# A change to a kernel

A Trainium2 kernel in raw Bass. Each change is traced through the code before it is run; then its result is given, and at the end why.

## The inputs

From the reference program:

~~~python
kernel_name = 'mk_prb_d1_jaxref_r4_476f96'
~~~

The reference program's inputs, by name, type and shape:

~~~text
L0_attn_u: float32 [1, 2048, 512]
L0_attn_in_proj_w: float32 [2320, 512]
L0_attn_conv_w: float32 [1280, 4]
L0_attn_conv_b: float32 [1280]
L0_attn_dt_bias: float32 [16]
L0_attn_A_log: float32 [16]
L0_attn_D_skip: float32 [16]
L0_attn_norm_w: float32 [1024]
L0_attn_out_proj_w: float32 [512, 1024]
L0_ffn_w_gate_router: float32 [8, 512]
L0_ffn_w_gate_proj: float32 [8, 192, 512]
L0_ffn_w_up_proj: float32 [8, 192, 512]
L0_ffn_w_down_proj: float32 [8, 512, 192]
~~~

## The kernel

This version passes the check below. Parts that the changes do not touch are left out, as marked.

~~~python
from contextlib import ExitStack
import concourse.bass as bass
from concourse import mybir
ALU = mybir.AluOpType
ACT = mybir.ActivationFunctionType
AX = mybir.AxisListType
F32 = mybir.dt.float32
F32R = mybir.dt.float32r
BF16 = mybir.dt.bfloat16
U32 = mybir.dt.uint32
I32 = mybir.dt.int32
SIZES = {F32: 4, F32R: 4, BF16: 2, U32: 4, I32: 4}
P = 128
TOKENS, D = 2048, 512
KD = D // P
INNER, STATE, HEADS, HD, TAPS = 1024, 128, 16, 64, 4
XB = INNER // P
CB = XB + 2
E, F = 8, 192
FH = F // 2
T = TOKENS // P
G = T // 2
GT = 2 * P
C = HEADS + E
HALO = TAPS - 1
J = 2 * T + E - 1
ROW = {}
for _name, _n in (("rank", E), ("full", T), ("before", E * E), ("tile", J)):
    ROW[_name] = slice(sum(s.stop - s.start for s in ROW.values()), sum(s.stop - s.start for s in ROW.values()) + _n)
ROW_N = max(s.stop for s in ROW.values())
EPS = 1e-5
BIG = 1.0e30
CR = 1
GU, DW = KD * 2 * F, 2 * D
SLOT = 2 * GU + 2 * DW
PAIRS = ((True, 0), (True, 1), (True, 2), (False, 0), (True, 3), (True, 4), (False, 1), (False, 2), (False, 3))
NP = len(PAIRS)
NX, NZ = CB // 2, XB // 2
TAKEN = ((0, 1, 2, 3), (4, 5, 6, 7, 8))
ON_POOL = (3, 5, 7, 8)
RING = 8
class Area:
    def __init__(self, nc, start, end):
        self.nc, self.at, self.end = nc, start, end
    def __call__(self, name, shape, dt=F32):
        size = SIZES[dt]
        for n in shape[1:]:
            size *= n
        at, self.at = self.at, self.at + (size + 31) // 32 * 32
        assert self.at <= self.end, (name, self.at, self.end)
        return self.nc.alloc_sbuf_tensor_at(name, shape, dt, offset=at)
class Chain:
    def __init__(self, eng, semaphore):
        self.eng, self.semaphore, self.n = eng, semaphore, 0
    def after(self):
        if self.n:
            self.eng.wait_ge(self.semaphore, self.n)
    def step(self, ins):
        ins.then_inc(self.semaphore, 1)
        self.n += 1
def need(eng, semaphore, n):
    if n > 0:
        eng.wait_ge(semaphore, n)
def static(i, *values):
    return isinstance(i, int) and i in values
def bank_of(g, n):
    if g == 0:
        return n % 2
    return ((1, 0, 1, 0, 1, 1, 0, 1, 0) if g < G - 1 else (1, 0, 1, 0, 0, 1, 0, 1, 0))[n]
def low_before(n):
    return sum((k in ON_POOL) == (n in ON_POOL) for k in range(n))
def block(nc, x, w_in, w_dtr, w_out, conv_w_in, conv_b_in, dt_bias, a_log, d_skip_in, norm_w_in, w_gu, w_down, ident_in,
          tri_in, row_in, tok_in, sel_in, tab_in, out):
    with ExitStack() as ctx:
        def sem(name):
            return ctx.enter_context(nc.semaphore(name))
        def dram(name, shape):
            return nc.dram_tensor(name, shape, F32, kind="Internal").ap()
        xn_d = dram("xn_d", (TOKENS + P, D))
        cs_d = dram("cs_d", (T, HEADS, P))
        tab_d = dram("tab_d", (P * J, 2))
        start = (nc.sbuf_base + 63) // 32 * 32
        top = nc.sbuf_usable_end // 32 * 32
        sb = Area(nc, start, top)
        ident = sb("ident", [P, P])
        tri = sb("tri", [P, P])
        cs_tok = sb("cs_tok", [P, RING, HEADS])
        dt_tok = sb("dt_tok", [P, RING, HEADS])
        conv_w, conv_b = sb("conv_w", [P, CB, TAPS]), sb("conv_b", [P, CB])
        d_skip, norm_w = sb("d_skip", [P, XB]), sb("norm_w", [P, XB])
        ones, nhalf = sb("ones", [P, 1]), sb("nhalf", [P, 2])
        wrs = sb("wrs", [P, KD, 2 * C], F32R)
        lg = sb("lg", [P, T, C])
        row = sb("row", [P, ROW_N])
        tokc = sb("tokc", [P, T])
        bias_bc = sb("bias_bc", [P, HEADS])
        a_bc = sb("a_bc", [P, HEADS])
        sel = sb("sel", [2 * C, C])
# ... lines 99 to 105 left out
        rt = sb("rt", [2 * C, GT])
        tab = sb("tab", [P, J, 2])
        eidx = sb("eidx", [1, J], I32)
        packed = sb("packed", [1, (J - 3) // 2], I32)
        pairs = sb("pairs", [P, 2 * T, 2])
# ... lines 111 to 135 left out
        for i in range(2):
            xin.append(Area(nc, sb.at, top)(f"xin{i}", [P, 2, D]))
            xl.append(sb(f"xl{i}", [P, KD, GT], F32R))
            xh.append(sb(f"xh{i}", [P, KD, GT], F32R))
        second = sb.at
        xs.append(sb("xs1", [P, CB, GT]))
        zs_at = sb.at
        zs.append(sb("zs1", [P, XB, GT]))
        xfirst = [Area(nc, ysq_at, top)("xfirst0", [P, 2, D]), Area(nc, y_at, top)("xfirst1", [P, 2, D])]
        wr_raw = Area(nc, xdd_at, top)("wr_raw", [P, KD, C])
        rs = Area(nc, left, left + (second - left) // 2)
        e8 = [rs(f"rt8_{i}", [P, T, E]) for i in range(5)]
        t1 = [rs(f"rt1_{i}", [P, T]) for i in range(6)]
        gt = rs("gt", [P, E, T])
        tiles, base, end = (rs(n, [P, E]) for n in ("tiles", "base", "end"))
        slots = rs("slots", [P, 2 * T])
        slot_u, hi_u, lo_u = (rs(n, [P, 2 * T], U32) for n in ("slot_u", "hi_u", "lo_u"))
        hi_f, lo_f = rs("hi_f", [P, 2 * T]), rs("lo_f", [P, 2 * T])
        stri_b, ones_b = rs("stri_b", [P, P], BF16), rs("ones_b", [P, P], BF16)
        picks = rs("picks", [P, T + 1, E], BF16)
        ecmp = rs("ecmp", [1, J, E])
        ef = rs("ef", [1, J + 1])
        pf = rs("pf", [1, (J - 3) // 2])
        es = Area(nc, left, second)
        xgl = [es(f"xgl{i}", [P, KD, P], F32R) for i in range(2)]
        th, hg, h = (es(n, [P, F]) for n in ("th", "hg", "h"))
        es = Area(nc, left + (second - left) // 2, second)
        xg = [es(f"xg{i}", [P, D]) for i in range(2)]
        xgh = [es(f"xgh{i}", [P, KD, P], F32R) for i in range(2)]
        es = Area(nc, zs_at, sb.at)
        hh = [es(f"hh{i}", [FH, 2, P], F32R) for i in range(2)]
        hl = [es(f"hl{i}", [FH, 2, P], F32R) for i in range(2)]
        yo = [es(f"yo{i}", [P, D]) for i in range(2)]
        with ExitStack() as scan_banks:
            def pb(name, shape):
                return scan_banks.enter_context(nc.psum_tensor(name, shape, F32))
# ... lines 172 to 176 left out
        with ExitStack() as expert_banks:
            def pb(name, shape):
                return expert_banks.enter_context(nc.psum_tensor(name, shape, F32))
# ... lines 180 to 182 left out
            phs = pb("phs", [P, 2, 2, P])
        ph = [phs[0:FH, i, :, :] for i in range(2)]
        pk_b, pk_cum, pk_cb = pk[:, 0:P], pk[:, P:P + 2 * HEADS], pk[:, 2 * P:3 * P]
        pk_ss, pk_rows = pk[:, P + 2 * HEADS:P + 2 * HEADS + 1], pk[0:2 * HEADS, 3 * P:4 * P]
        rows_sb = rt[0:2 * HEADS, 0:P]
        x_in = [sem(f"x_in{i}") for i in range(2)]
        wr_in, ident_in_s, c_in, dt_in, tri_in_s = sem("wr_in"), sem("ident_in"), sem("c_in"), sem("dt_in"), sem("tri_in")
        sel_in_s, row_in_s, wo_in = sem("sel_in"), sem("row_in"), sem("wo_in")
        w_raw = [sem(f"w_raw{n}") for n in range(NP)]
        pad_out, tab_set = sem("pad_out"), sem("tab_set")
        zero_done, nh_done = sem("zero_done"), sem("nh_done")
        prep = sem("prep")
        bn_done, ln_d, ln_p, veps_done = sem("bn_done"), sem("ln_d"), sem("ln_p"), sem("veps_done")
        rstdx_done, xn_done = sem("rstdx_done"), sem("xn_done")
        xn_out = [sem(f"xn_out{i}") for i in range(2)]
        turned, xh_done, xl_done = sem("turned"), sem("xh_done"), sem("xl_done")
        wr_hi, wr_done = sem("wr_hi"), sem("wr_done")
        r_done, rt_done, j_done, lg_done = sem("r_done"), sem("rt_done"), sem("j_done"), sem("lg_done")
        soft, neg_done, ex_done, dt_done, da_done = sem("soft"), sem("neg_done"), sem("ex_done"), sem("dt_done"), sem("da_done")
# ... lines 202 to 204 left out
        w_hi, w_lo_d, w_lo_p, wo_done = sem("w_hi"), sem("w_lo_d"), sem("w_lo_p"), sem("wo_done")
        in_full, inx_free, inz_free, tz_done = sem("in_full"), sem("inx_free"), sem("inz_free"), sem("tz_done")
        halo, tap, ctap, txd, xs_done = sem("halo"), sem("tap"), sem("ctap"), sem("txd"), sem("xs_done")
        bc_in = [sem(f"bc_in{i}") for i in range(2)]
        e2_in, res_in = sem("e2_in"), sem("res_in")
# ... lines 210 to 217 left out
        route_sem, e1, b1, picks_done, pos_done, pos_read = (sem("route"), sem("e1"), sem("b1"), sem("picks_done"),
                                                             sem("pos_done"), sem("pos_read"))
        pairs_done, eidx_done, tab_put, tab_in_s = sem("pairs_done"), sem("eidx_done"), sem("tab_put"), sem("tab_loaded")
        ew_in = [sem(f"ew_in{e}") for e in range(E)]
        ew_hi, gu_lo_done, d_lo_done = sem("ew_hi"), sem("gu_lo"), sem("d_lo")
        xg_in = [sem(f"xg_in{i}") for i in range(2)]
        gtr, x_hi, x_lo, gu = sem("gtr"), sem("x_hi"), sem("x_lo"), sem("gu")
        th_done, hg_done, h_done, htr = sem("th_done"), sem("hg_done"), sem("h_done"), sem("htr")
        h_hi, h_lo, down, y_done = sem("h_hi"), sem("h_lo"), sem("down"), sem("y_done")
        y_out = [sem(f"y_out{i}") for i in range(2)]
        x_g = x.rearrange("(q t p) d -> q p t d", p=P, t=2)
        xn_g = xn_d[0:TOKENS, :].rearrange("(q t p) d -> q p t d", p=P, t=2)
        x_t = x.rearrange("(t p) d -> t p d", p=P)
        out_t = out[0:TOKENS, :].rearrange("(t p) d -> t p d", p=P)
        cs_rows = cs_d.rearrange("(g t) h l -> g (t h) l", t=2)
        def x_of(q):
            return xfirst[q] if q < 2 else xin[q % 2]
        def columns(n):
            convolved, i = PAIRS[n]
            at = (2 * i + (0 if convolved else CB)) * P
            return slice(at, at + 2 * P)
        def slot_part(e, at, n, rows=P):
            return ew[0:rows, e, at:at + n]
        def gu_hi(e):
            return slot_part(e, 0, GU)
        def gu_lo(e):
            return slot_part(e, GU, GU)
        def d_hi(e):
            return slot_part(e, 2 * GU, DW, FH)
        def d_lo(e):
            return slot_part(e, 2 * GU + DW, DW, FH)
        def heads(vec, c):
            return vec[c][:, :].rearrange("p (a b) -> p b a", a=2).unsqueeze(3).broadcast_to([P, XB, 2, HD])
        def by_twos(eng, body, first):
            with eng.Fori((first - 1) // 2, (J - 3) // 2) as i:
                body(i * 2 + 1, 1, i)
                body(i * 2 + 2, 0, i + 1)
            for j in range(J - 2, J):
                body(j, j % 2, j // 2)
        def sync(sp):
            def load_x(q):
                need(sp, in_full, NP * (q - 1))
                sp.dma_start(x_of(q)[:, :, :], x_g[q]).then_inc(x_in[q % 2], 16)
            def load_w(n):
                sp.dma_start(w_as_read[:, n, 1, :, :], w_in[:, :, columns(n)]).then_inc(w_raw[n], 16)
            def store_xn(q):
                sp.wait_ge(xn_done, 2 * q + 2)
                sp.dma_start(xn_g[q], x_of(q)[:, :, :]).then_inc(xn_out[q % 2], 16)
            def store_rows(q):
                sp.wait_ge(rows_copied, q + 1)
                sp.dma_start(cs_rows[q], rows_sb).then_inc(cs_out, 16)
            def load_decays(t):
                sp.wait_ge(cs_out, 16 * (t // 2 + 1))
                need(sp, ydiag, 2 * (t - 1))
                sp.dma_start(m[t % 2][:, :, :], cs_d[t].unsqueeze(0).broadcast_to([P, HEADS, P])).then_inc(bc_in[t % 2], 16)
            def load_decays2(t):
                need(sp, yadd, t)
                for half in range(2):
                    sp.dma_start(e2[half * HD:(half + 1) * HD, :, :],
                                 cs_d[t][half * XB:(half + 1) * XB, :].unsqueeze(0).broadcast_to([HD, XB, P])
                                 ).then_inc(e2_in, 16)
            def load_res(t):
                need(sp, o_done, t)
                sp.dma_start(res[:, :], x_t[t]).then_inc(res_in, 16)
            def store(t):
                sp.wait_ge(o_done, t + 1)
                sp.dma_start(out_t[t], o[:, :]).then_inc(o_out, 16)
# ... lines 285 to 293 left out
            load_x(1)
            sp.dma_start(sel[:, :], sel_in).then_inc(sel_in_s, 16)
            sp.dma_start(bias_bc[:, :], dt_bias.broadcast_to([P, HEADS])).then_inc(dt_in, 16)
            sp.dma_start(a_bc[:, :], a_log.broadcast_to([P, HEADS])).then_inc(dt_in, 16)
            load_w(3)
            load_w(4)
            sp.dma_start(tri[:, :], tri_in).then_inc(tri_in_s, 16)
            for n in range(5, NP):
                load_w(n)
            store_xn(0)
            store_xn(1)
            sp.dma_start(wo[:, :, :], w_out).then_inc(wo_in, 16)
            sp.dma_start(row[:, :], row_in.broadcast_to([P, ROW_N])).then_inc(row_in_s, 16)
            sp.dma_start(tokc[:, :], tok_in).then_inc(row_in_s, 16)
            store_rows(0)
            load_decays(0)
# ... lines 310 to 316 left out
                    load_decays(t + 1)
                if t:
                    load_decays2(t)
                    store(t - 1)
                    load_res(t)
                if c == 0 and g + 2 < G:
                    store_xn(g + 2)
                if c == 0 and g + 1 < G:
                    store_rows(g + 1)
            sp.wait_ge(ydiag, 2 * T)
            load_expert(sp, 5)
            sp.wait_ge(ss, T)
            load_expert(sp, 6)
            load_expert(sp, 7)
            store(T - 1)
            sp.wait_ge(o_out, 16 * T)
        def load_expert(eng, e):
            eng.dma_start(gu_lo(e).bitcast(F32), w_gu[e].rearrange("p k n -> p (k n)")).then_inc(ew_in[e], 16)
            eng.dma_start(d_lo(e).bitcast(F32), w_down[e].rearrange("p k n -> p (k n)")).then_inc(ew_in[e], 16)
        def gpsimd(pool):
            norm = Chain(pool, ln_p)
            def weight_low(n):
                pool.wait_ge(w_hi, n + 1)
                pool.tensor_tensor(whl[:, n, 1, :, :], w_as_read[:, n, 1, :, :], whl[:, n, 0, :, :].bitcast(F32),
                                   ALU.subtract).then_inc(w_lo_p, 1)
            def layer_norm(q):
# ... lines 343 to 348 left out
                norm.after()
                norm.step(pool.tensor_scalar(mean[:, :], mean[:, :], 0.5, None, ALU.mult))
                norm.step(pool.tensor_scalar(dif[:, :], dif[:, :], 0.5, None, ALU.mult))
                norm.step(pool.tensor_scalar(veps[:, :], veps[:, :], 1.0 / D, EPS, ALU.mult, ALU.add))
                norm.after()
# ... lines 354 to 363 left out
            pool.memset(nhalf[:, :], -0.5).then_inc(nh_done, 1)
            pool.memset(o[:, :], 0.0).then_inc(zero_done, 1)
            pool.wait_ge(nh_done, 1)
            pool.wait_ge(veps_done, 1)
            pool.tensor_tensor(rstdx[:, :], veps[:, :], nhalf[:, :], ALU.pow).then_inc(rstdx_done, 1)
            layer_norm(1)
            for n in ON_POOL:
                weight_low(n)
            pool.wait_ge(zero_done, 1)
            pool.dma_start(xn_d[TOKENS:TOKENS + P, :], o[:, :]).then_inc(pad_out, 16)
            pool.dma_start(out[TOKENS:TOKENS + P, :], o[:, :]).then_inc(pad_out, 16)
            pool.dma_start(tab_d, tab_in).then_inc(tab_set, 16)
            def sums(t):
                pool.wait_ge(ysqd, t + 1)
                pool.tensor_tensor(ysq[:, 0:4, :], ysq[:, 0:4, :], ysq[:, 4:8, :], ALU.add).then_inc(tree, 1)
                pool.wait_ge(tree, t * 3 + 1)
                pool.tensor_tensor(ysq[:, 0:2, :], ysq[:, 0:2, :], ysq[:, 2:4, :], ALU.add).then_inc(tree, 1)
                pool.wait_ge(tree, t * 3 + 2)
                pool.tensor_tensor(ysq[:, 0:1, :], ysq[:, 0:1, :], ysq[:, 1:2, :], ALU.add).then_inc(tree, 1)
            def factor(t):
                pool.wait_ge(var_done, t + 1)
                need(pool, o_done, t)
                pool.tensor_tensor(rstd[:, :], var[:, :], nhalf[:, 0:1], ALU.pow).then_inc(rstd_done, 1)
            def put(first, last):
                pool.wait_ge(pairs_done, 3)
                pool.wait_ge(tab_set, 16)
                for n in range(first, last):
                    pool.indirect_dma_start(tab_d, bass.IndirectOffsetOnAxis(ap=slot_row[:, n:n + 1], axis=0),
                                            pairs[:, n, :], None).then_inc(tab_put, 16)
            for t in range(T):
                g, c = t // 2, t % 2
# ... lines 395 to 413 left out
                elif t == T - 2:
                    put(26, 32)
                    pool.wait_ge(tab_put, 16 * 2 * T)
                    pool.dma_start(tab[:, :, :], tab_d.rearrange("(p j) c -> p j c", p=P)).then_inc(tab_in_s, 16)
                if t == T - 1:
                    break
# ... lines 420 to 432 left out
            def gather(j):
                if j >= 2:
                    pool.wait_ge(gtr, j - 1 + CR)
                pool.indirect_dma_start(xg[j % 2][:, :], None, xn_d,
                                        bass.IndirectOffsetOnAxis(ap=tab[:, j, 0:1].bitcast(U32), axis=0)
                                        ).then_inc(xg_in[j % 2], 16)
            def add_rows(j):
                pool.wait_ge(y_done, j + 1 + CR)
                if j == 0:
                    pool.wait_ge(o_out, 16 * T)
                else:
                    pool.wait_ge(y_out[(j - 1) % 2], 16 * ((j - 1) // 2 + 1))
                pool.indirect_dma_start(out, bass.IndirectOffsetOnAxis(ap=tab[:, j, 0:1].bitcast(U32), axis=0),
                                        yo[j % 2][:, :], None, compute_op=ALU.add).then_inc(y_out[j % 2], 16)
            pool.wait_ge(tab_in_s, 16)
            pool.wait_ge(pad_out, 32)
            pool.wait_ge(in_full, NP * G)
            for i in range(2):
                pool.wait_ge(xn_out[i], 16 * (G // 2))
            gather(0)
            gather(1)
            sums(T - 1)
            factor(T - 1)
            gather(2)
            for j in range(J + 1):
# ... lines 458 to 461 left out
            for i in range(2):
                pool.wait_ge(y_out[i], 16 * ((J + 1 - i) // 2))
        def expert_high(act, e):
            act.wait_ge(ew_in[e], 32)
            act.copy(gu_hi(e), gu_lo(e).bitcast(F32)).then_inc(ew_hi, 1)
            act.copy(d_hi(e), d_lo(e).bitcast(F32)).then_inc(ew_hi, 1)
        def expert_low(dve, e):
            dve.wait_ge(ew_hi, 2 * e + 1)
            dve.tensor_tensor(gu_lo(e), gu_lo(e).bitcast(F32), gu_hi(e).bitcast(F32), ALU.subtract
                              ).then_inc(gu_lo_done, 1)
            dve.wait_ge(ew_hi, 2 * e + 2)
            dve.tensor_tensor(d_lo(e), d_lo(e).bitcast(F32), d_hi(e).bitcast(F32), ALU.subtract).then_inc(d_lo_done, 1)
        def turned_half(q, half):
            if q < 2:
                return (pxb, py)[q][half][:, :, :].rearrange("p (k a) l -> p k (a l)", k=2)
            return pi[half][:, :, :]
        def router_out(q):
            if q < 2:
                return po[0:2 * C, 0:GT], po[:, GT:GT + 2 * C]
            return pi[0][0:2 * C, 0, :], pi[0][:, 1, 0:2 * C]
        def of_ring(ring, q):
            at = 2 * q % RING
            return ring[:, at:at + 2, :]
        def scalar(act):
            def weight_high(n):
                act.wait_ge(w_raw[n], 16)
                act.copy(whl[:, n, 0, :, :], w_as_read[:, n, 1, :, :]).then_inc(w_hi, 1)
            def group_high(q):
                for half in range(2):
                    act.wait_ge(turned, 2 * q + half + 1)
                    act.copy(xh[q % 2][:, 2 * half:2 * half + 2, :], turned_half(q, half)).then_inc(xh_done, 1)
            def router_rows(q):
                act.wait_ge(r_done, q + 1)
                need(act, j_done, q)
                if q >= 2:
                    act.wait_ge(cs_out, 16 * q)
                act.copy(rt[:, :], router_out(q)[0]).then_inc(rt_done, 1)
            def scores(q):
                act.wait_ge(j_done, q + 1)
                act.copy(lg[:, 2 * q:2 * q + 2, :].rearrange("p t c -> p (t c)"), router_out(q)[1]).then_inc(lg_done, 1)
            def step_exp(q):
                act.wait_ge(neg_done, q + 1)
                act.activation(ex[:, :, :], ex[:, :, :], ACT.Exp).then_inc(ex_done, 1)
            def stage(g, n):
                par = g % 2
                bank = pi[bank_of(g, n)]
                convolved, i = PAIRS[n]
                act.wait_ge(in_full, g * NP + n + 1)
                if convolved:
                    if i == 0:
# ... lines 512 to 522 left out
                if n and convolved:
                    act.wait_ge(ctap, g * (3 * CB) + 6 * i + 6)
                    if i >= 2 or g:
                        act.wait_ge(xs_done, g * NX + i - 1)
                    act.activation(tx[i % 2][:, :, :], xs[par][:, 2 * i:2 * i + 2, :], ACT.Tanh).then_inc(txd, 1)
            def decay_factors(t):
                c = t % 2
                act.wait_ge(dsub, t + 1)
                need(act, cdec, t - 1)
                act.activation(dec[c][:, :], dec[c][:, :], ACT.Exp)
                act.activation(cd[c][:, :], m[c][:, :, P - 1], ACT.Exp).then_inc(dec_done, 1)
                act.wait_ge(dec_done, t + 1)
            def kernel_part(t, part, parts):
                c = t % 2
                for hd in range(HEADS * part // parts, HEADS * (part + 1) // parts):
                    act.activation(m[c][:, hd, :], m[c][:, hd, :], ACT.Relu, bias=cs_tok[:, t % RING, hd:hd + 1],
                                   scale=-1.0).then_inc(seg, 1)
                if part == parts - 1:
                    act.wait_ge(seg, t * HEADS + HEADS)
                    act.activation(m[c][:, :, :], m[c][:, :, :], ACT.Exp, scale=-1.0).then_inc(me, 1)
# ... lines 543 to 592 left out
            for t in range(T):
# ... lines 594 to 600 left out
                if t == T - 2:
                    act.wait_ge(in_full, NP * G)
                    for e in range(3):
                        load_expert(act, e)
                    act.wait_ge(ctap, 3 * CB * G)
                    load_expert(act, 3)
                for n in taken[:1]:
# ... lines 608 to 644 left out
            def high(j, par):
                act.wait_ge(gtr, j + 1 + CR)
                act.copy(xgh[par][:, :, :], px[par][:, :, :]).then_inc(x_hi, 1)
            def result(j, par, r):
                act.wait_ge(down, j + 1 + CR)
                if not static(j, 0, 1):
                    act.wait_ge(y_out[par], r * 16)
                act.activation(yo[par][:, :], pd[par][:, :], ACT.Copy,
                               scale=tab[:, bass.ds(j, 1), 1:2].rearrange("p j c -> p (j c)")).then_inc(y_done, 1)
            def body(j, par, r):
                act.wait_ge(gu, j + 1)
                act.wait_ge(hg_done, j + CR)
                act.activation(th[:, :], pg[par][:, 0:F], ACT.Tanh, scale=0.5).then_inc(th_done, 1)
                if not static(j, J - 2, J - 1):
                    high(j + 2, par)
                if not static(j, 0):
                    result(j - 1, 1 - par, r - 1 + par)
                act.wait_ge(htr, j + 1)
                act.copy(hh[par][:, :, :], ph[par]).then_inc(h_hi, 1)
# ... lines 664 to 672 left out
        def vector(dve):
# ... lines 674 to 676 left out
            def statistics(q):
                dve.wait_ge(x_in[q % 2], 16 * (q // 2 + 1))
                need(dve, xn_done, 2 * (q - 1))
                for c in range(2):
                    dve.bn_stats(stats[q % 2][:, c, :], x_of(q)[:, c, :]).then_inc(bn_done, 1)
# ... lines 682 to 699 left out
            def group_low(q):
                dve.wait_ge(turned, 2 * q + 2)
                if q >= 2:
                    dve.wait_ge(xn_out[q % 2], 16 * (q // 2 + 1))
                for half in range(2):
                    ks = slice(2 * half, 2 * half + 2)
                    dve.wait_ge(xh_done, 2 * q + half + 1)
                    dve.tensor_tensor(xl[q % 2][:, ks, :], turned_half(q, half), xh[q % 2][:, ks, :].bitcast(F32),
                                      ALU.subtract).then_inc(xl_done, 1)
            def weight_low(n):
                dve.wait_ge(w_hi, n + 1)
                dve.tensor_tensor(whl[:, n, 1, :, :], w_as_read[:, n, 1, :, :], whl[:, n, 0, :, :].bitcast(F32),
                                  ALU.subtract).then_inc(w_lo_d, 1)
# ... lines 713 to 751 left out
            def time_steps(q, first, last):
                for n in range(first, last):
                    time_step(q, n)
            def stage(g, n):
                par = g % 2
                convolved, i = PAIRS[n]
                if convolved:
                    for k in range(1, TAPS):
                        for b in (2 * i, 2 * i + 1):
                            if k == 1:
                                dve.wait_ge(tap, g * CB + b + 1)
                            else:
                                dve.wait_ge(ctap, g * (3 * CB) + 6 * i + 2 * (k - 1) + (b - 2 * i) - 1)
                            dve.scalar_tensor_tensor(out=xs[par][:, b, :], in0=raw[:, b, k:k + GT],
                                                     scalar=conv_w[:, b, k:k + 1], in1=xs[par][:, b, :],
                                                     op0=ALU.mult, op1=ALU.add).then_inc(ctap, 1)
                else:
                    dve.wait_ge(tz_done, g * NZ + i + 1)
# ... lines 770 to 778 left out
            def decay_differences(t):
                c = t % 2
                dve.wait_ge(bc_in[c], 16 * (t // 2 + 1))
                dve.wait_ge(cs_done, t // 2 + 1)
                need(dve, xdd_done, t - 1)
                dve.tensor_tensor(dec[c][:, :], m[c][:, :, P - 1], cs_tok[:, t % RING, :], ALU.subtract).then_inc(dsub, 1)
            def cumulated(q):
                if q == 0:
                    dve.wait_ge(cum_done, 1)
                dve.tensor_copy(of_ring(cs_tok, q).rearrange("p t h -> p (t h)"), pk_cum).then_inc(cs_done, 1)
            def decay_rows(q):
                dve.wait_ge(rows_done, q + 1)
                dve.wait_ge(j_done, max(q + 1, 2))
                dve.tensor_copy(rows_sb, pk_rows).then_inc(rows_copied, 1)
            def variance(t):
                dve.wait_ge(ss, t + 1)
                dve.tensor_scalar(var[:, :], pk_ss, 1.0 / INNER, 4 * EPS, ALU.mult, ALU.add).then_inc(var_done, 1)
            def finish(t):
                dve.wait_ge(rstd_done, t + 1)
                dve.wait_ge(op, t + 1)
                dve.wait_ge(res_in, 16 * (t + 1))
                if t:
                    dve.wait_ge(o_out, 16 * t)
                else:
                    dve.wait_ge(pad_out, 32)
                dve.scalar_tensor_tensor(out=o[:, :], in0=po[:, :], scalar=rstd[:, 0:1], in1=res[:, :],
                                         op0=ALU.mult, op1=ALU.add).then_inc(o_done, 1)
            one1, one2, w1, rest, w2 = e8
            m1, i1, m2, p1, p2, i2 = t1
            sc = lg[:, :, HEADS:C]
            rank3 = row[:, ROW["rank"]].unsqueeze(1).broadcast_to([P, T, E])
            def per_tile(ap):
                return ap.unsqueeze(2).broadcast_to([P, T, E])
            def choose(part):
                if part == 0:
                    dve.wait_ge(in_full, NP * (G - 1))
                    dve.wait_ge(lg_done, G)
                    dve.wait_ge(row_in_s, 32)
# ... lines 817 to 894 left out
            def experts_of_tiles():
                by_step = ef[:, :].rearrange("o (i two) -> o two i", two=2)
                low, high = slice(0, (J - 3) // 2), slice(1, (J - 1) // 2)
                route.after()
                route.step(dve.tensor_tensor(ecmp[:, :, :], row[0:1, ROW["tile"]].unsqueeze(2).broadcast_to([1, J, E]),
                                             end[0:1, :].unsqueeze(1).broadcast_to([1, J, E]), ALU.is_ge))
                route.after()
                route.step(dve.tensor_reduce(ef[:, 0:J], ecmp[:, :, :], AX.X, ALU.add))
                route.after()
                route.step(dve.tensor_scalar(ef[:, 0:J], ef[:, 0:J], float(E - 1), None, ALU.min))
                route.after()
                dve.tensor_copy(eidx[:, :], ef[:, 0:J]).then_inc(eidx_done, 1)
                route.step(dve.scalar_tensor_tensor(out=pf[:, :], in0=by_step[:, 1, high], scalar=float(E),
                                                    in1=by_step[:, 0, high], op0=ALU.mult, op1=ALU.add))
                route.after()
                route.step(dve.scalar_tensor_tensor(out=pf[:, :], in0=pf[:, :], scalar=float(E),
                                                    in1=by_step[:, 1, low], op0=ALU.mult, op1=ALU.add))
                route.after()
                route.step(dve.scalar_tensor_tensor(out=pf[:, :], in0=pf[:, :], scalar=float(E),
                                                    in1=by_step[:, 0, low], op0=ALU.mult, op1=ALU.add))
                route.after()
                dve.tensor_copy(packed[:, :], pf[:, :]).then_inc(eidx_done, 1)
            dve.memset(ones[:, :], 1.0).then_inc(prep, 1)
            dve.memset(raw[:, :, GT:GT + HALO], 0.0).then_inc(prep, 1)
            dve.memset(carry[:, :, :, :], 0.0).then_inc(prep, 1)
            statistics(0)
            first_norm()
            weight_low(0)
            group_low(0)
            dve.wait_ge(wr_hi, 1)
            dve.tensor_tensor(wrs[:, :, C:2 * C], wr_raw[:, :, :], wrs[:, :, 0:C].bitcast(F32), ALU.subtract
                              ).then_inc(wr_done, 1)
            weight_low(1)
            statistics(1)
            dve.wait_ge(c_in, 64)
            dve.tensor_scalar(conv_w[:, :, :], conv_w[:, :, :], 0.5, None, ALU.mult).then_inc(prep, 1)
            dve.tensor_scalar(conv_b[:, :], conv_b[:, :], 0.5, None, ALU.mult).then_inc(prep, 1)
            weight_low(2)
            stage(0, 0)
# ... lines 934 to 961 left out
                def decayed(half):
                    blocks = slice(4 * half, 4 * half + 4)
                    dve.wait_ge(yoff, t * 2 + half + 1)
                    dve.wait_ge(e2_done, t + 1)
                    dve.tensor_tensor(e2[:, blocks, :], py[0][:, :, :], e2[:, blocks, :], ALU.mult).then_inc(ye, 1)
# ... lines 967 to 1066 left out
            def low(j, par):
                dve.wait_ge(x_hi, j + 1)
                dve.tensor_tensor(xgl[par][:, :, :], px[par][:, :, :], xgh[par][:, :, :].bitcast(F32),
                                  ALU.subtract).then_inc(x_lo, 1)
# ... lines 1071 to 1092 left out
        def tensor(pe):
            def conv_free(g, n):
                pe.wait_ge(inx_free, NX * g + PAIRS[n][1] + 1)
            def gate_free(g, n):
                pe.wait_ge(inz_free, NZ * g + PAIRS[n][1] + 1)
            def pair_free(g, n):
                conv_free(g, n) if PAIRS[n][0] else gate_free(g, n)
            def turn_group(q):
                pe.wait_ge(xn_done, 2 * q + 2)
                for half in range(2):
                    if q >= 2:
                        pair_free(q - 1, 1 + half)
                    for k in range(2):
                        for c in range(2):
                            kk = 2 * half + k
                            tr = pe.transpose(turned_half(q, half)[:, k, c * P:(c + 1) * P],
                                              x_of(q)[:, c, kk * P:(kk + 1) * P], ident[:, :])
                    tr.then_inc(turned, 1)
# ... lines 1111 to 1123 left out
            def join(q):
                pe.wait_ge(rt_done, q + 1)
                pe.wait_ge(sel_in_s, 16)
                for c in range(2):
                    mm = pe.matmul(router_out(q)[1][:, c * C:(c + 1) * C], rt[:, c * P:(c + 1) * P], sel[:, :],
                                   start=True, stop=True)
                mm.then_inc(j_done, 1)
            def cumulate(q):
                pe.wait_ge(da_done, q + 1)
                if q == 0:
                    pe.wait_ge(tri_in_s, 16)
                pe.matmul(pk_cum, tri[:, :], da[:, :, :].rearrange("p t h -> p (t h)"), start=True, stop=True
                          ).then_inc(cum_done, 1)
            def rows_of(q):
                pe.wait_ge(cs_done, q + 1)
                pe.transpose(pk_rows, of_ring(cs_tok, q).rearrange("p t h -> p (t h)"), ident[:, :]).then_inc(rows_done, 1)
            def stage(g, n):
                if g == 0:
                    pe.wait_ge(w_lo_p if n in ON_POOL else w_lo_d, low_before(n) + 1)
                if n == 0:
                    pe.wait_ge(xl_done, 2 * g + 2)
# ... lines 1145 to 1172 left out
                for hf in range(2):
                    k3 = 0
                    for lo, xx in ((0, xh[g % 2]), (1, xh[g % 2]), (0, xl[g % 2])):
                        for k in range(KD):
                            mm = pe.matmul(bank[:, hf, :], whl[:, n, lo, k, hf * P:(hf + 1) * P], xx[:, k, :],
                                           start=k3 == 0, stop=k3 == 11)
                            k3 += 1
                mm.then_inc(in_full, 1)
            def count_picks():
                ppos = pi[1][:, :, :].rearrange("p a l -> p (a l)")[:, 0:(T + 1) * E].rearrange("p (t e) -> p t e", e=E)
                pair_free(G - 1, 2)
                pe.wait_ge(picks_done, 1)
                pe.matmul(ppos.rearrange("p t e -> p (t e)"), stri_b[:, :], picks[:, :, :].rearrange("p t e -> p (t e)"),
                          start=True, stop=False)
                for t in range(T):
                    mm = pe.matmul(ppos[:, t + 1:T + 1, :], ones_b[:, :], picks[:, t:t + 1, :].broadcast_to([P, T - t, E]),
                                   start=False, stop=t == T - 1)
                mm.then_inc(pos_done, 1)
# ... lines 1191 to 1228 left out
                def stages(n):
                    for k in taken[n:n + 1]:
                        stage(g + 1, k)
                def off(half):
                    need(pe, ye, t * 2 + half)
                    for b in range(4):
                        cols = carry[:, 4 * half + b, :, :].rearrange("p a d -> p (a d)")
                        mm = pe.matmul(py[0][:, b, :], cols, xs[par][:, XB + 1, tok], start=True, stop=True)
                    mm.then_inc(yoff, 1)
                def diag(half):
                    need(pe, yd, t * 2 + half)
                    for b in range(4):
                        for a in range(2):
                            mm = pe.matmul(py[1][a * HD:(a + 1) * HD, b, :], xdt[:, 4 * half + b, a, :],
                                           m[c][:, a * XB + 4 * half + b, :], start=True, stop=True)
                    mm.then_inc(ydiag, 1)
# ... lines 1245 to 1300 left out
            def turn(j, par, r):
                pe.wait_ge(xg_in[par], r * 16 + 16)
                if not static(j, 0):
                    pe.wait_ge(x_lo, j - 1 + CR)
                for k in range(KD):
                    tr = pe.transpose(px[par][:, k, :], xg[par][:, k * P:(k + 1) * P], ident[:, :])
                tr.then_inc(gtr, 1)
            guh, gul, dh, dl = (0, 2 * F, P), (GU, 2 * F, P), (2 * GU, D, FH), (2 * GU + DW, D, FH)
            def of(ww, e, k):
                at, n, rows = ww
                return ew[0:rows, bass.ds(e, 1), at + k * n:at + (k + 1) * n].rearrange("p e n -> p (e n)")
            def gate_up(j, par, e):
                pe.wait_ge(x_lo, j + 1 + CR)
                pe.wait_ge(h_done, j + 1)
                if static(j, *range(E)):
                    pe.wait_ge(gu_lo_done, j + 1)
                n = 0
                for xx, ww in ((xgh, guh), (xgh, gul), (xgl, guh)):
                    for k in range(KD):
                        mm = pe.matmul(pg[par][:, 0:2 * F], xx[par][:, k, :], of(ww, e, k), start=n == 0, stop=n == 11)
                        n += 1
                mm.then_inc(gu, 1)
            def down_product(j, par, e):
                pe.wait_ge(h_lo, j + 3)
                if not static(j, 0):
                    pe.wait_ge(y_done, j - 1 + CR)
                if static(j, *range(E)):
                    pe.wait_ge(d_lo_done, j + 1)
                n = 0
                for xx, ww in ((hh, dh), (hh, dl), (hl, dh)):
                    for k in range(2):
                        mm = pe.matmul(pd[par][:, :], xx[par][:, k, :], of(ww, e, k), start=n == 0, stop=n == 5)
                        n += 1
                mm.then_inc(down, 1)
            def turn_hidden(j, par):
                pe.wait_ge(h_done, j + 3)
                pe.wait_ge(h_lo, j + 1)
                if static(j, 0):
                    pe.wait_ge(var_done, T)
                for k in range(2):
                    tr = pe.transpose(ph[par][:, k, :], h[:, k * FH:(k + 1) * FH], ident[:, :])
                tr.then_inc(htr, 1)
            def expert_of(j):
                return pe.value_load(eidx[0:1, bass.ds(j, 1)], min_val=0, max_val=E - 1)
            def body(j, par, r):
                if static(j, 0):
                    following = expert_of(1)
                elif static(j, J - 1):
                    before = expert_of(j - 1)
                elif isinstance(j, int):
                    before, following = expert_of(j - 1), expert_of(j + 1)
                elif par == 1:
                    both[:] = [pe.value_load(packed[0:1, bass.ds(r, 1)], min_val=0, max_val=E ** 4 - 1)]
                    before, following = both[0] & (E - 1), (both[0] >> 6) & (E - 1)
                else:
                    before, following = (both[0] >> 3) & (E - 1), (both[0] >> 9) & (E - 1)
                if not static(j, J - 2, J - 1):
                    turn(j + 2, par, r + 1)
                if not static(j, 0):
                    down_product(j - 1, 1 - par, before)
                turn_hidden(j, par)
                if not static(j, J - 1):
                    gate_up(j + 1, 1 - par, following)
            both = []
            pe.wait_ge(eidx_done, 2)
            pe.wait_ge(inz_free, NZ * G)
            turn(0, 0, 0)
            turn(1, 1, 0)
            project(T - 1)
            gate_up(0, 0, expert_of(0))
            for j in range(9):
                body(j, j % 2, j // 2)
            by_twos(pe, body, 9)
            down_product(J - 1, (J - 1) % 2, expert_of(J - 1))
# ... lines 1375 to 1380 left out
def kernel(**inputs):
    import numpy as np
    import concourse.bacc as bacc
    from concourse.bass_utils import run_bass_kernel_spmd as run
    a = {k: np.ascontiguousarray(v) for k, v in inputs.items()}
    w = a["L0_attn_in_proj_w"]
    zw, xw, dtw = w[:INNER], w[INNER:INNER + CB * P], w[INNER + CB * P:]
    def by_half(vec):
        return vec.reshape(XB, 2, -1).transpose(1, 0, 2).reshape(vec.shape)
    def rows(wt, n):
        return np.ascontiguousarray(wt.reshape(n, P, -1).transpose(1, 0, 2))
    row = np.zeros((1, ROW_N), np.float32)
    row[0, ROW["rank"]] = np.arange(E, 0, -1)
    row[0, ROW["full"]] = np.arange(T) * P
    row[0, ROW["full"]][0] = -1
    row[0, ROW["before"]] = np.tril(np.ones((E, E)), -1).reshape(-1)
    row[0, ROW["tile"]] = np.arange(J)
    tab = np.zeros((P, J, 2), np.uint32)
    tab[:, :, 0] = TOKENS + np.arange(P)[:, None]
    gu = np.concatenate([a["L0_ffn_w_gate_proj"], a["L0_ffn_w_up_proj"]], axis=1)
    arrays = {
        "x": a["L0_attn_u"].reshape(TOKENS, D),
        "w_in": rows(np.concatenate([xw, zw]).T, KD),
        "w_dtr": rows(np.concatenate([by_half(dtw), a["L0_ffn_w_gate_router"]]).T, KD),
        "w_out": rows(a["L0_attn_out_proj_w"].T, XB),
        "conv_w": rows(a["L0_attn_conv_w"], CB),
        "conv_b": np.ascontiguousarray(a["L0_attn_conv_b"].reshape(CB, P).T),
        "dt_bias": by_half(a["L0_attn_dt_bias"]).reshape(1, HEADS),
        "a_log": by_half(a["L0_attn_A_log"]).reshape(1, HEADS),
        "d_skip": np.ascontiguousarray(np.repeat(a["L0_attn_D_skip"], HD).reshape(XB, P).T),
        "norm_w": np.ascontiguousarray(a["L0_attn_norm_w"].reshape(XB, P).T),
        "w_gu": np.ascontiguousarray(gu.transpose(0, 2, 1).reshape(E, KD, P, 2 * F).transpose(0, 2, 1, 3)),
        "w_down": np.ascontiguousarray(a["L0_ffn_w_down_proj"].transpose(0, 2, 1).reshape(E, 2, FH, D)
                                       .transpose(0, 2, 1, 3)),
        "ident_in": np.eye(P, dtype=np.float32),
        "tri_in": np.triu(np.ones((P, P), np.float32)),
        "row_in": row,
        "tok_in": np.ascontiguousarray(np.arange(TOKENS, dtype=np.float32).reshape(T, P).T),
        "sel_in": np.ascontiguousarray(np.tile(np.eye(C, dtype=np.float32), (2, 1))),
        "tab_in": tab.view(np.float32).reshape(P * J, 2),
    }
    nc = bacc.Bacc("TRN2", target_bir_lowering=False, num_devices=1)
    args = [nc.dram_tensor(f"in_{n}", v.shape, F32, kind="ExternalInput").ap() for n, v in arrays.items()]
    args.append(nc.dram_tensor("out", (TOKENS + P, D), F32, kind="ExternalOutput").ap())
    block(nc, *args)
    r = run(nc, [{f"in_{n}": v for n, v in arrays.items()}], core_ids=[0])
    return r.results[0]["out"][:TOKENS].reshape(a["L0_attn_u"].shape)
~~~

## The check

Each version is built for the chip and then run in the instruction-level simulator with its race detector on. The run must end, and the outputs must be finite and agree with the reference within bounds. A version can fail by a data race, a semaphore race, a deadlock, NaN or inf, wrong values, a read of memory that it has not written, or a refusal by the build. The simulator fills memory that was never written with NaN and refuses most reads of bytes that still belong to an earlier tile.

## Change 1, to the kernel above

~~~diff
--- before.py
+++ after.py
@@ -441,7 +441,7 @@
                 if j == 0:
                     pool.wait_ge(o_out, 16 * T)
                 else:
-                    pool.wait_ge(y_out[(j - 1) % 2], 16 * ((j - 1) // 2 + 1))
+                    need(pool, y_out[j % 2], 16 * (j // 2))
                 pool.indirect_dma_start(out, bass.IndirectOffsetOnAxis(ap=tab[:, j, 0:1].bitcast(U32), axis=0),
                                         yo[j % 2][:, :], None, compute_op=ALU.add).then_inc(y_out[j % 2], 16)
             pool.wait_ge(tab_in_s, 16)
~~~

### Trace

1. The diff has one hunk, in `add_rows(j)`. For j ≥ 1, `pool.wait_ge(y_out[(j - 1) % 2], 16 * ((j - 1) // 2 + 1))` becomes `need(pool, y_out[j % 2], 16 * (j // 2))`. It touches semaphores `y_out[0]` and `y_out[1]`, buffers `yo[0]` and `yo[1]`, and the DRAM tensor `out`. No shape, space or operand changes.

2. Old waits by hand. j=1: `y_out[0]` ≥ 16, scatter 0 landed. j=2: `y_out[1]` ≥ 16, scatter 1 landed. j=19: `y_out[0]` ≥ 160, scatter 18. j=38: `y_out[1]` ≥ 304, scatter 37. Each accumulate therefore starts after its predecessor, and all accumulates form one chain.

3. New waits by hand. j=1: `need` with 0 emits nothing. j=2: `y_out[0]` ≥ 16, scatter 0. j=19: `y_out[1]` ≥ 144, which is scatters 1 through 17. j=38: `y_out[0]` ≥ 304, scatters 0 through 36. Scatter j-1 is no longer named by any of these.

4. Can the new wait hang? Even j from 0 to 36 gives 19 increments of 16, or 304, before j=38; the wait is met. The final wait `16 * ((J + 1 - i) // 2)` with J=39 is 320 for i=0 and 304 for i=1, matching 20 even and 19 odd scatters. No cycle appears.

5. Is there a semaphore race on `y_out`? Scatter j raises `y_out[j % 2]` only after 16·(j//2) is reached, so at most one increment series per semaphore is in flight. A full multiple of 16 still means exactly those scatters landed. This is clean.

6. Is `yo[par]` overwritten while a scatter reads it? `result` waits `act.wait_ge(y_out[par], r * 16)` before its write for j ≥ 2, and scatter j waits `y_done` ≥ j + 1 + CR. Both sides of `yo` remain ordered.

7. Is scatter j ordered after scatter j-1 by some other road? `y_done` for j comes from `result(j)`, whose waits are `down` at j + 1 + CR and `y_out[par]` for scatter j-2. `down` follows `h_lo`, `y_done` at j - 1 + CR and the weight counts; none waits for scatter j-1 to land. The gathers wait `gtr`. Lines 458 to 461, the loop around these calls, are left out. On the printed lines both scatters can be in flight, since issue on Pool's queue gives no completion order. The Trainium skill's DMA: Bandwidth & Descriptors page says that two DMAs on one engine or queue are not ordered, and that an accumulate beside another access of the same bytes loses a write unless the earlier semaphore is awaited.

8. Do adjacent tiles name the same bytes of `out`? Within one expert a token appears once. At an expert boundary, the count matmuls (`stri_b`, then `ones_b` over later tiles) suggest token order, so late tokens meet early ones and real rows probably stay apart; `choose` and the placement lines are left out.

9. The padding rows are another matter. `tab[:, :, 0] = TOKENS + np.arange(P)[:, None]` gives every unfilled slot of partition p the row TOKENS + p, the same for every j. There are 4096 picks, or 32 full tiles, and eight experts add roughly half a tile each, about 36 used tiles out of J = 39. Tiles such as 36, 37 and 38 would then be all padding, and each names rows 2048 to 2175.

10. Following j=37 and j=38: scatter 37 read-modify-writes `out[2048:2176]`; scatter 38 waits only for `y_out[0]` ≥ 304, then read-modify-writes the same rows. Nothing orders them. A detector that takes the whole of `out` as the target meets the conflict already at j=0 and j=1; one using real rows meets it at the padding tiles.

11. Does `put` weaken this? It issues `tab_d` scatters with no wait between them, yet those slots are distinct per pick and plain writes. That is consistent with a check by actual rows, and it leaves step 10 standing, though it does raise doubt about how dynamic targets are tracked.

12. Would values be wrong? `results[0]["out"][:TOKENS]` drops the padding rows, so a lost addition there would stay invisible; values alone probably agree. The ordering fault comes first: unordered accumulates into `out`. Forecast: a data race on `out`, with a smaller chance that the detector does not follow these indirect targets.

Verdict before the run: it fails with a data race (chance of passing: 21 in 100).

### Result

The version failed with a data race.

~~~text
RaceCondition: Single-core race (core 0)
READ(out) without proper synchronization with prior op WRITE(out) that updates y_out1 to 288, but this READ only waited on y_out1 >= 272. Both are SDMA packets (numbered per (queue, engine) ring, over the whole run, in the order their producers registered them): prior is packet #110 on SWDGE queue 0 (qPoolDynamic) engine 0; current is packet #111 on SWDGE queue 0 (qPoolDynamic) engine 0: same ring (engine 0), but no packet from #110 up to (not including) #111 carries DMB, and a bit on the later packet itself orders nothing before it. Remedy: DMB on the earlier packet (or one between them) if t [cut]
Prior Instruction I-1328 :  PL DMACopy out=[dt.float32@out_set:[[512, 2176], [1, 512]]] in=[dt.float32@yo1_161_set:[[512, 128], [1, 512]], dt.uint32@tab_83_set+70:[[78, 128], [1, 1]], R[Pool_last_index_1326]] queue=qPoolDynamic mode=Copy oob_is_err=True cce_op=AluOpType.add single_packet=False ant_dge_precooked=False  update:S[y_out1]+=16
Current Instruction I-1333 :  PL DMACopy out=[dt.float32@out_set:[[512, 2176], [1, 512]]] in=[dt.float32@yo0_160_set:[[512, 128], [1, 512]], dt.uint32@tab_83_set+72:[[78, 128], [1, 1]], R[Pool_last_index_1331]] queue=qPoolDynamic mode=Copy oob_is_err=True cce_op=AluOpType.add single_packet=False ant_dge_precooked=False  update:S[y_out0]+=16
~~~

## Trying a fix

Step 10 found it. Column offsets +70 and +72 of `tab` are scatters 35 and 36; 35 brings `y_out1` to 288, while 36 knows only 272. The tail, where all-padding tiles can occur, must regain the predecessor's wait beside `need`; earlier tiles keep the relaxation.

~~~diff
--- before.py
+++ after.py
@@ -443,4 +443,6 @@
                 else:
                     need(pool, y_out[j % 2], 16 * (j // 2))
+                    if j >= 2 * T:
+                        pool.wait_ge(y_out[(j - 1) % 2], 16 * ((j - 1) // 2 + 1))
                 pool.indirect_dma_start(out, bass.IndirectOffsetOnAxis(ap=tab[:, j, 0:1].bitcast(U32), axis=0),
                                         yo[j % 2][:, :], None, compute_op=ALU.add).then_inc(y_out[j % 2], 16)
~~~

From j=32 on, both semaphores are awaited, so scatter 36 starts after 34 and 35; the waits name scatters already issued, so no cycle arises. The run reported no earlier pair, which suggests that the relaxed tiles share no rows under this input. That rests on the routing: an expert with at most 128 picks could put shared padding rows in adjacent tiles before 32, and real rows could meet at a boundary. A second report there is the main risk. Chance of passing: 88 in 100.

The patched version passed the check.

By the printed waits, each scatter from 32 on starts after all earlier ones have landed, and with that the check found no race; it was not run on a chip. The patch cures the reported fault for this routing and gives up the overlap in the tail. Below 32 the relaxed wait stays; other routings were not run. "at most 128 picks" is off by one: exactly 128 fill a tile without padding, and the whole-tile placement it assumes rests on left-out lines.

## Why change 1 failed

The old wait of `add_rows(j)` named scatter j-1, which chained every accumulate into `out`; that chain was the protection. The deciding rule is on the Trainium skill's page DMA: Bandwidth & Descriptors: even in one ring, an accumulate's read is not ordered after an earlier accumulate's write, and a write that lands between another accumulate's read and its write is lost. On a chip the page's lost addition is real, but in padding rows `[:TOKENS]` discards it. Whether real rows of neighbouring experts can collide depends on the routing and was not run.

The trace in hindsight. The forecast was right. Step 7 decided it, and steps 9 and 10 found the shared padding rows, though the runs print no row numbers. Step 10 followed tiles 37 and 38; the reported pair is two tiles earlier, likely by the same mechanism. The result bears on the doubts of steps 10 and 11: the check follows the indirect targets closely enough to report so late a pair, not tiles 0 and 1. Step 8 rested on left-out placement lines; the patched version keeps the relaxed wait below tile 32, expert changes included, so "probably stay apart" is borne out at most for this input. Step 9's tile count was an estimate, and step 12's agreeing values were not run on the failing version.

To carry over. When a wait between an accumulating DMA, direct or indirect, and an earlier access of its destination is loosened or dropped, check whether the accesses left unordered can name the same bytes, here rows of neighbouring tiles with padding rows and expert changes included, because sharing a queue does not order an accumulate's read after an earlier write.
